# A change to a kernel

A Trainium2 kernel in Tile for eight cores. Each change is traced through the code before it is run; then its result is given, and at the end why.

## The inputs

From the reference program:

~~~python
kernel_name = 'mk_cond_resid_d2_seqx_r2_c152d2'
~~~

The reference program's inputs, by name, type and shape, before any split over the cores:

~~~text
x: bfloat16 [4, 1024, 1024]
fside_BxSx1_0: bfloat16 [4, 1024, 1]
cond_2048: bfloat16 [4, 1024]
L1_cond_W_emb: bfloat16 [1024, 2048]
L1_cond_b_emb: bfloat16 [2048]
L1_cond_g_norm: bfloat16 [1024]
L1_cond_W_qkv: bfloat16 [1024, 3072]
L1_cond_g_q: bfloat16 [64]
L1_cond_g_k: bfloat16 [64]
L1_cond_W_out: bfloat16 [1024, 1024]
~~~

## The kernel

This version passes the check below.

~~~python
import numpy as np
import concourse.bass as bass
import concourse.tile as tile
from concourse import mybir
from concourse.libnrt import (
    PhysicalAddress,
    get_dma_mask_from_physical,
    logical_to_physical_core_id,
)
from concourse.masks import make_identity
F32 = mybir.dt.float32
BF16 = mybir.dt.bfloat16
AF = mybir.ActivationFunctionType
ALU = mybir.AluOpType
AX = mybir.AxisListType
P = 128
K_TOP = 10240
SAMPLE_TARGET = 2340
GRID_S = [r / 2048 for r in (0.5, 0.75, 0.92, 1.06, 1.2, 1.7)]
GRID_E = [0.82, 0.89, 0.92, 0.945, 0.97, 1.0]
NF = 4
LOGIT_MAX = 80.0
WINDOW = 27.0
PAIR = ("core_a", "core_b")
ALL = ("core_a", "core_b", "hbm")
def input_shard_spec():
    return {
        "x": (PAIR, None, None),
        "fside_BxSx1_0": (PAIR, None, None),
        "L1_cond_W_emb": (None, ALL),
        "L1_cond_b_emb": (ALL,),
    }
def _peer(arm, rank):
    lg = arm.logical - arm.logical % 8 + rank
    phys = logical_to_physical_core_id(lg, arm.pa.node_id, trn_type="TRN2")
    pa = PhysicalAddress.from_phys(phys, arm.pa.node_id)
    return pa, get_dma_mask_from_physical(arm.pa.phys, phys)
def kernel(tc, ins, outs):
    nc = tc.nc
    from contextlib import ExitStack
    with ExitStack() as es:
        _body(es, tc, nc, ins, outs[0])
def _body(es, tc, nc, ins, out):
    x, fs, cond = ins["x"], ins["fside_BxSx1_0"], ins["cond_2048"]
    w_emb, b_emb = ins["L1_cond_W_emb"], ins["L1_cond_b_emb"]
    w_qkv, w_out = ins["L1_cond_W_qkv"], ins["L1_cond_W_out"]
    g_norm, g_q, g_k = ins["L1_cond_g_norm"], ins["L1_cond_g_q"], ins["L1_cond_g_k"]
    cst = es.enter_context(tc.sbuf_pool(name="cst", bufs=1))
    wts = es.enter_context(tc.sbuf_pool(name="wts", bufs=1))
    big = es.enter_context(tc.sbuf_pool(name="big", bufs=1))
    sm = es.enter_context(tc.sbuf_pool(name="sm", bufs=4))
    al = es.enter_context(tc.sbuf_pool(name="al", bufs=1))
    wk = es.enter_context(tc.sbuf_pool(name="wk", bufs=2))
    pmm = es.enter_context(tc.psum_pool(name="pmm", bufs=2))
    pms = es.enter_context(tc.psum_pool(name="pms", bufs=1))
    pss = es.enter_context(tc.psum_pool(name="pss", bufs=2))
    pso = es.enter_context(tc.psum_pool(name="pso", bufs=1))
    dram = es.enter_context(tc.tile_pool(name="dram", bufs=1, space=bass.MemoryType.DRAM))
    pid = nc.partition_id()
    batch = pid // 2
    half = pid % 2
    nc.scalar.preload_act_table_set("natural_log_exp_and_others")
    ident = cst.tile([P, P], BF16, name="ident")
    make_identity(nc, ident[:])
    ident_f = cst.tile([P, P], F32, name="ident_f")
    make_identity(nc, ident_f[:])
    ones_f = cst.tile([P, P], F32, name="ones_f")
    nc.gpsimd.memset(ones_f[:], 1.0)
    nhalf_f = cst.tile([P, P], F32, name="nhalf_f")
    nc.gpsimd.memset(nhalf_f[:], -0.5)
    ones_b = cst.tile([P, P], BF16, name="ones_b")
    nc.gpsimd.memset(ones_b[:], 1.0)
    nhalf_b = cst.tile([P, P], BF16, name="nhalf_b")
    nc.gpsimd.memset(nhalf_b[:], -0.5)
    c128 = cst.tile([P, 4], BF16, name="c128")
    nc.gpsimd.memset(c128[:], 128.0)
    bones = cst.tile([P, P], BF16, name="bones")
    nc.gpsimd.memset(bones[:], 0.0)
    nc.gpsimd.memset(bones[0:64, 0:64], 1.0)
    nc.gpsimd.memset(bones[64:128, 64:128], 1.0)
    eps = cst.tile([P, 1], F32, name="eps")
    nc.gpsimd.memset(eps[:], 1e-6)
    neg = cst.tile([P, P], F32, name="neg")
    nc.gpsimd.memset(neg[:], -3.0e38)
    own0 = half * 512
    oth0 = 512 - half * 512
    xt = big.tile([P, 4, 1024], BF16, name="xt")
    st = cst.tile([P, 4], BF16, name="st")
    trow = cst.tile([P, 1024], BF16, name="trow")
    nc.sync.dma_start(out=xt[:, 0, :], in_=x[0, bass.ds(own0, P), :])
    nc.scalar.dma_start(out=st[:], in_=fs[0, bass.ds(own0, 512), :].rearrange("(r p) o -> p (r o)", p=P))
    for r in range(1, 4):
        nc.sync.dma_start(out=xt[:, r, :], in_=x[0, bass.ds(own0 + r * P, P), :])
    nc.scalar.dma_start(out=trow[:], in_=cond[bass.ds(batch, 1), :].to_broadcast([P, 1024]))
    n_gr = len(GRID_S) + len(GRID_E) + 1
    consts = nc.inline_tensor(np.tile(np.concatenate([np.array(GRID_S + GRID_E + [1.0], dtype=np.float32)]), (P, 1)), name="consts")
    gr = cst.tile([P, n_gr], F32, name="gr")
    nc.sync.dma_start(out=gr[:], in_=consts[:, :])
    wemb_t = al.tile([P, 8, 256], BF16, name="wemb_t", offset=40960)
    cond_t = cst.tile([4, 1024], BF16, name="cond_t")
    nc.sync.dma_start(out=cond_t[:], in_=cond[:, :])
    bemb_t = cst.tile([P, 2], BF16, name="bemb_t")
    nc.sync.dma_start(out=bemb_t[:], in_=b_emb.rearrange("(j p) -> p j", p=P))
    nc.sync.dma_start(out=wemb_t[:], in_=w_emb.rearrange("(k p) n -> p k n", p=P))
    wqkv_t = wts.tile([P, 8, 3072], BF16, name="wqkv_t")
    wv = w_qkv.rearrange("(k p) n -> p k n", p=P)
    wout_t = wts.tile([P, 8, 1024], BF16, name="wout_t")
    def load_qkv(part, after=None):
        if after is not None:
            nc.gpsimd.tensor_copy(wqkv_t[0:1, 0, part * 1024 : part * 1024 + 1], after)
        nc.sync.dma_start(out=wqkv_t[:, :, part * 1024 : part * 1024 + 1024], in_=wv[:, :, part * 1024 : part * 1024 + 1024])
    load_qkv(1)
    eye4 = nc.inline_tensor(np.eye(4, dtype=np.float32), name="eye4")
    bsel = cst.tile([P, 4], F32, name="bsel")
    nc.sync.dma_start(out=bsel[:], in_=eye4[bass.ds(batch, 1), :].to_broadcast([P, 4]))
    gn = cst.tile([P, 8], BF16, name="gn")
    nc.sync.dma_start(out=gn[:], in_=g_norm.rearrange("(k p) -> p k", p=P))
    gqk = cst.tile([P, 2], BF16, name="gqk")
    for j, g in enumerate((g_q, g_k)):
        for i in range(2):
            nc.sync.dma_start(out=gqk[64 * i : 64 * i + 64, j : j + 1], in_=g.rearrange("(p o) -> p o", o=1))
    ss_mine = cst.tile([P, 8], F32, name="ss_mine")
    ss_all = cst.tile([P, 8, 8], F32, name="ss_all")
    fl_all = cst.tile([P, 8, 1], F32, name="fl_all")
    samp = cst.tile([P, 2, 128], F32, name="samp")
    cand = cst.tile([P, 2, 132], F32, name="cand")
    k_peer = big.tile([P, 8, 512], BF16, name="k_peer")
    v_own = big.tile([P, 2, 4, 8, 65], BF16, name="v_own")
    v_peer = big.tile([P, 2, 4, 8, 65], BF16, name="v_peer")
    recv = [dram.tile([P, 7, 2, 512], BF16, name=f"recv{r}") for r in range(4)]
    for n in range(2):
        nc.gpsimd.memset(v_own[:, n, :, :, 64:65], 1.0)
    cc = es.enter_context(
        tc.collective(
            replica_groups=[list(range(8))],
            shared_outs=[fl_all[:], ss_all[:], samp[:, 1, :], cand[:, 1, :], k_peer[:], v_peer[:]] + [t[:] for t in recv],
            sems=19,
        )
    )
    s_ss, s_smp, s_cand = cc.sems[:3]
    s_k, s_v, s_o, s_f = cc.sems[3:11], cc.sems[11:13], cc.sems[13:18], cc.sems[18]
    def swap(dst, src, sem):
        for arm in tc.SwitchCoreId([mybir.EngineType.Pool], n=128):
            pa, mask = _peer(arm, (arm.logical % 8) ^ 1)
            cc.remote_dma(dst, src, remote_sem=sem, pid=pa.pnc, routing_id=pa.rid, dma_engine_mask=mask)
            cc.wait_inc(sem, mask.bit_count(), acquire=[dst])
    v = al.tile([P, 4, 1024], F32, name="v", offset=0)
    exs = [al.tile([P, 1024], F32, name=f"ex{i}", offset=16384 + 4096 * i) for i in range(2)]
    sqs = [al.tile([P, 1024], BF16, name=f"sq{i}", offset=40960 + 2048 * i) for i in range(2)]
    ws = [al.tile([P, 1024], F32, name=f"w{i}", offset=24576 + 4096 * i) for i in range(3)]
    ws = [ws[0], ws[1], ws[0], ws[2]]
    junk_a = al.tile([P, 1024], BF16, name="junk_a", offset=36864)
    junk_v = al.tile([P, 256], F32, name="junk_v", offset=38912)
    def gate_values(xr, sr, vr, base, ex, pool_max=False):
        eng = nc.gpsimd if pool_max else nc.vector
        m1 = wk.tile([P, 512], BF16, name="m1")
        eng.tensor_max(m1[:], xr[:, 0:512], xr[:, 512:1024])
        m2 = wk.tile([P, 256], BF16, name="m2")
        eng.tensor_max(m2[:], m1[:, 0:256], m1[:, 256:512])
        nmx = sm.tile([P, 1], F32, name="nmx")
        nc.vector.tensor_reduce(nmx[:], m2[:], AX.X, ALU.max, negate=True)
        ssum = sm.tile([P, 1], F32, name="ssum")
        nc.scalar.activation(ex[:], xr, AF.Exp, bias=nmx[:], accum_out=ssum[:])
        ci = sm.tile([P, 1], F32, name="ci")
        nc.vector.reciprocal(ci[:], ssum[:])
        nc.vector.tensor_scalar(ci[:], ci[:], sr, 1.0 / 32.0, ALU.mult, ALU.mult)
        nc.vector.scalar_tensor_tensor(vr, ex[:], ci[:], trow[:], ALU.mult, ALU.mult)
        nc.vector.copy_predicated(vr[:, bass.ds(base, P)], ident_f[:].bitcast(mybir.dt.uint32), neg[:])
    for r in range(4):
        gate_values(xt[:, r, :], st[:, r : r + 1], v[:, r, :], own0 + r * P, exs[r % 2])
        for j in range(4):
            c0 = 256 * r + 64 * j
            nc.vector.max(samp[:, 0, (4 * r + j) * 8 : (4 * r + j) * 8 + 8], v[:, r, c0 : c0 + 64])
    swap(samp[:, 1, :], samp[:, 0, :], s_smp)
    et_ps = pmm.tile([P, 8, 4], BF16, tag="mm", name="et_ps")
    for k in range(8):
        nc.tensor.transpose(et_ps[:, k, :], cond_t[:, k * P : k * P + P], ident[0:4, 0:4])
    embT = cst.tile([P, 8, 4], BF16, name="embT")
    nc.vector.tensor_copy(embT[:], et_ps[:])
    ss_ps = pmm.tile([P, 2, 4], F32, tag="mm", name="ss_ps")
    for j in range(2):
        for k in range(8):
            nc.tensor.matmul(ss_ps[:, j, :], lhsT=wemb_t[:, k, j * P : j * P + P], rhs=embT[:, k, :], start=k == 0, stop=k == 7)
    for j in range(2):
        nc.vector.tensor_scalar(ss_mine[:, 4 * j : 4 * j + 4], ss_ps[:, j, :], bemb_t[:, j : j + 1], None, ALU.add)
    inc = cc.remote_dma_broadcast_einops(ss_all[:], ss_mine[:], remote_sem=s_ss, repeat="R p f -> S p R f")
    def count_grid(data, tg, n, nd):
        cnt = sm.tile([P, 8], BF16, name="cnt")
        for g in range(n):
            if g < nd:
                nc.vector.tensor_scalar(junk_v[:].rearrange("p (a b) -> p a b", a=2), data, tg[:, g : g + 1], None, ALU.is_ge, ALU.add, accum_out=cnt[:, g : g + 1])
            else:
                nc.scalar.activation(junk_a[:, 0:256].rearrange("p (a b) -> p a b", a=2), data, AF.Sign, bias=tg[:, g : g + 1], scale=-1.0, accum_out=cnt[:, g : g + 1])
        c_ps = pmm.tile([P, 8], F32, tag="mm", name="c_ps")
        nc.tensor.matmul(c_ps[:, 0:nd], lhsT=ones_b[:], rhs=cnt[:, 0:nd], start=True, stop=True)
        nc.tensor.matmul(c_ps[:, nd:n], lhsT=ones_b[:], rhs=c128[:, 0 : n - nd], start=True, stop=False)
        nc.tensor.matmul(c_ps[:, nd:n], lhsT=nhalf_b[:], rhs=cnt[:, nd:n], start=False, stop=True)
        return c_ps
    def interp(tg, off, c_ps, n, target, sub, nxt, n2):
        tgn0 = sm.tile([P, 16], F32, name="tgn0")
        nc.gpsimd.tensor_scalar(tgn0[:, 0:n2], gr[:, nxt : nxt + n2], tg[:, 0:1], None, ALU.mult)
        dt_ = sm.tile([P, 16], F32, name="dt_")
        nc.gpsimd.tensor_sub(dt_[:, 0 : n - 1], tg[:, 1:n], tg[:, 0 : n - 1])
        num = sm.tile([P, 16], F32, name="num")
        nc.vector.tensor_scalar(num[:, 0:n], c_ps[:, 0:n], target, sub, ALU.subtract, ALU.add)
        den = sm.tile([P, 16], F32, name="den")
        nc.vector.scalar_tensor_tensor(den[:, 0 : n - 1], num[:, 0 : n - 1], 0.25, num[:, 1:n], ALU.add, ALU.subtract)
        nc.vector.reciprocal(den[:, 0 : n - 1], den[:, 0 : n - 1])
        nc.vector.scalar_tensor_tensor(num[:, 0 : n - 1], num[:, 0 : n - 1], 0.0, den[:, 0 : n - 1], ALU.max, ALU.mult)
        acc = sm.tile([P, 1], F32, name="acc")
        nc.vector.scalar_tensor_tensor(den[:, 0 : n - 1], num[:, 0 : n - 1], 1.0, dt_[:, 0 : n - 1], ALU.min, ALU.mult, accum_out=acc[:])
        tgn = sm.tile([P, 16], F32, name="tgn")
        nc.vector.scalar_tensor_tensor(tgn[:, 0:n2], gr[:, nxt : nxt + n2], acc[:], tgn0[:, 0:n2], ALU.mult, ALU.add)
        return tgn
    es.enter_context(nc.allow_low_precision(reason="integers up to 256 are exact in bf16"))
    n_s, n_e = len(GRID_S), len(GRID_E)
    one_c = n_s + n_e
    sv = samp[:].rearrange("p a (s e) -> p a s e", e=8)
    sg = sm.tile([P, 1], BF16, name="sg")
    with nc.allow_low_precision(reason="only places the search grid"):
        nc.vector.tensor_reduce(sg[:], sv[:, 0, :, 0], AX.X, ALU.add)
    t0_ps = pmm.tile([P, 1], F32, tag="mm", name="t0_ps")
    nc.tensor.matmul(t0_ps[:], lhsT=ones_b[:], rhs=sg[:], start=True, stop=True)
    tgs = sm.tile([P, 8], F32, name="tgs")
    nc.vector.tensor_scalar(tgs[:, 0:n_s], gr[:, 0:n_s], t0_ps[:], None, ALU.mult)
    load_qkv(2, samp[0:1, 1, 0:1])
    tge = interp(tgs, 0, count_grid(samp[:], tgs, n_s, 4), n_s, float(SAMPLE_TARGET), 0.0, n_s, n_e)
    t_hi = tge[:, n_e - 1 : n_e]
    nc.gpsimd.tensor_scalar(ws[3][:], v[:, 3, :], t_hi, None, ALU.is_lt)
    nc.gpsimd.tensor_mul(ws[3][:], ws[3][:], v[:, 3, :])
    for r in range(4):
        if r < 3:
            nc.vector.scalar_tensor_tensor(ws[r][:], v[:, r, :], t_hi, v[:, r, :], ALU.is_lt, ALU.mult)
        nc.scalar.activation(junk_a[:], v[:, r, :], AF.Sign, bias=t_hi, scale=-1.0, accum_out=cand[:, 0, 128 + r : 129 + r])
        for j in range(4):
            nc.vector.max(cand[:, 0, (4 * r + j) * 8 : (4 * r + j) * 8 + 8], ws[r][:, 256 * j : 256 * j + 256])
    swap(cand[:, 1, :], cand[:, 0, :], s_cand)
    cc.wait_inc(s_ss, inc, acquire=[ss_all[:]])
    sst = cst.tile([P, 16, 4], F32, name="sst")
    nc.vector.tensor_mul(sst[:], ss_all[:].rearrange("p r (j b) -> p (r j) b", b=4), bsel[:].unsqueeze(1).to_broadcast([P, 16, 4]))
    sst_r = cst.tile([P, 16], F32, name="sst_r")
    nc.vector.tensor_reduce(sst_r[:], sst[:], AX.X, ALU.add)
    a_t = cst.tile([P, 8], F32, name="a_t")
    b_t = cst.tile([P, 8], F32, name="b_t")
    nc.vector.scalar_tensor_tensor(a_t[:], sst_r[:, 0:8], 1.0, gn[:], ALU.add, ALU.mult)
    nc.vector.tensor_copy(b_t[:], sst_r[:, 8:16])
    gg = cst.tile([P, 1], F32, name="gg")
    nc.vector.tensor_scalar(gg[:], gqk[:, 0:1], gqk[:, 1:2], None, ALU.mult)
    nc.vector.tensor_scalar(gg[:], gg[:], 0.125, None, ALU.mult)
    sg2 = sm.tile([P, 1], F32, name="sg2")
    nc.vector.tensor_reduce(sg2[:], cand[:, :, 128:132], AX.XY, ALU.add)
    m_ps = pmm.tile([P, 1], F32, tag="mm", name="m_ps")
    nc.tensor.matmul(m_ps[:], lhsT=nhalf_f[:], rhs=sg2[:], start=True, stop=True)
    rank = sm.tile([P, 1], F32, name="rank")
    nc.vector.tensor_scalar(rank[:], m_ps[:], -1.0, float(K_TOP - 524288), ALU.mult, ALU.add)
    E = cand[:, :, 0:128]
    load_qkv(0, cand[0:1, 1, 0:1])
    nc.gpsimd.tensor_copy(wout_t[0:1, 0, 0:1], cand[0:1, 1, 0:1])
    nc.sync.dma_start(out=wout_t[:], in_=w_out.rearrange("(k p) n -> p k n", p=P))
    tg2 = interp(tge, n_s, count_grid(E, tge, n_e, 4), n_e, rank[:], float(WINDOW), one_c, 1)
    t_w = tg2[:, 0:1]
    w2 = wk.tile([P, 2, 128], F32, name="w2")
    nc.vector.scalar_tensor_tensor(w2[:], E, t_w, E, ALU.is_lt, ALU.mult)
    few = sm.tile([P, 8], F32, name="few")
    nc.vector.max(few[:], w2[:].rearrange("p a b -> p (a b)"))
    f_ps = pss.tile([P, 2, 512], F32, tag="s", name="f_ps")
    for j in range(NF):
        nc.tensor.matmul(f_ps[:, 0, j * P : j * P + P], lhsT=few[:, j : j + 1].to_broadcast([P, P]), rhs=ident_f[:], start=True, stop=True)
    fv = wk.tile([P, NF * P], F32, name="fv", bufs=1)
    nc.scalar.copy(fv[:], f_ps[:, 0, 0 : NF * P])
    cw = sm.tile([P, 1], BF16, name="cw")
    nc.vector.tensor_scalar(w2[:], E, t_w, None, ALU.is_ge, ALU.add, accum_out=cw[:])
    cw_ps = pmm.tile([P, 1], F32, tag="mm", name="cw_ps")
    nc.tensor.matmul(cw_ps[:], lhsT=ones_b[:], rhs=cw[:], start=True, stop=True)
    rk = sm.tile([P, 8], F32, name="rk")
    jv = wk.tile([P, NF * P], BF16, name="jv", bufs=1)
    for j in range(2):
        nc.vector.tensor_scalar(jv[:], fv[:], few[:, j : j + 1], None, ALU.is_ge, ALU.add, accum_out=rk[:, j : j + 1])
    for j in range(2, NF):
        nc.scalar.activation(junk_a[:, 0 : NF * P], fv[:], AF.Sign, bias=few[:, j : j + 1], scale=-1.0, accum_out=rk[:, j : j + 1])
    rank2 = sm.tile([P, 1], F32, name="rank2")
    nc.vector.tensor_sub(rank2[:], rank[:], cw_ps[:])
    nc.vector.tensor_scalar(rk[:, 2:NF], rk[:, 2:NF], -0.5, 0.5 * (NF * P + 1), ALU.mult, ALU.add)
    sel = sm.tile([P, 8], F32, name="sel")
    tsel = sm.tile([P, 1], F32, name="tsel")
    nc.vector.scalar_tensor_tensor(sel[:, 0:NF], rk[:, 0:NF], rank2[:], few[:, 0:NF], ALU.is_equal, ALU.mult, accum_out=tsel[:])
    thr_ps = pmm.tile([P, 1], F32, tag="mm", name="thr_ps")
    nc.tensor.matmul(thr_ps[:], lhsT=ones_f[:], rhs=tsel[:], start=True, stop=True)
    thr = cst.tile([P, 1], F32, name="thr")
    nc.vector.tensor_copy(thr[:], thr_ps[:])
    chk = sm.tile([P, 2], BF16, name="chk")
    nc.vector.tensor_scalar(w2[:], E, thr[:], None, ALU.is_ge, ALU.add, accum_out=chk[:, 0:1])
    j16 = sm.tile([P, 2, 16], F32, name="j16")
    cv = E.rearrange("p a (s e) -> p a s e", e=8)
    nc.vector.tensor_scalar(j16[:], cv[:, :, :, 7], thr[:], None, ALU.is_ge, ALU.add, accum_out=chk[:, 1:2])
    k_ps = pmm.tile([P, 2], F32, tag="mm", name="k_ps")
    nc.tensor.matmul(k_ps[:], lhsT=ones_b[:], rhs=chk[:], start=True, stop=True)
    bad = sm.tile([P, 3], F32, name="bad")
    nc.vector.tensor_scalar(bad[:, 0:1], k_ps[:, 0:1], rank[:], None, ALU.not_equal)
    nc.vector.tensor_scalar(bad[:, 1:2], thr[:], 0.0, None, ALU.is_le)
    nc.vector.tensor_copy(bad[:, 2:3], k_ps[:, 1:2])
    badi = cst.tile([P, 1], mybir.dt.int32, name="badi")
    bads = sm.tile([P, 1], F32, name="bads")
    nc.vector.tensor_reduce(bads[:], bad[:], AX.X, ALU.add)
    nc.vector.tensor_copy(badi[:], bads[:])
    xp = big.tile([P, 4, 1024], BF16, name="xp")
    xnT = al.tile([P, 8, 512], BF16, name="xnT", offset=45056)
    k_own = al.tile([P, 8, 512], BF16, name="k_own", offset=0)
    qT = al.tile([P, 8, 512], BF16, name="qT", offset=8192)
    def norm_rows():
        for r in range(4):
            nc.vector.scalar_tensor_tensor(xp[:, r, :], v[:, r, :], thr[:], xt[:, r, :], ALU.is_ge, ALU.add)
        for h in range(2):
            dgs = []
            for r in (2 * h, 2 * h + 1):
                sq = sqs[r % 2]
                ms = sm.tile([P, 1], F32, name="ms")
                nc.scalar.activation(sq[:], xp[:, r, :], AF.Square, accum_out=ms[:])
                rs = sm.tile([P, 1], F32, name="rs")
                nc.scalar.activation(rs[:], ms[:], AF.Ln, bias=eps[:], scale=1.0 / 1024)
                nc.scalar.activation(rs[:], rs[:], AF.Exp, scale=-0.5)
                dg = sm.tile([P, P], BF16, name="dg")
                nc.vector.tensor_scalar(dg[:], ident[:], rs[:], None, ALU.mult)
                dgs.append(dg)
            tps = [pss.tile([P, 2, 512], F32, tag="s", name="tp") for _ in range(2)]
            for q in range(2):
                r = 2 * h + q
                for k in range(8):
                    c0 = (k % 2) * 256 + q * P
                    nc.tensor.matmul(tps[k // 4][:, (k % 4) // 2, c0 : c0 + P], lhsT=xp[:, r, k * P : k * P + P], rhs=dgs[q][:], start=True, stop=True)
            for k in (0, 2, 1, 3, 4, 6, 5, 7):
                src = tps[k // 4][:, (k % 4) // 2, (k % 2) * 256 : (k % 2) * 256 + 256]
                dst = xnT[:, k, h * 256 : h * 256 + 256]
                if k % 4 < 2:
                    nc.vector.tensor_scalar(dst, src, a_t[:, k : k + 1], b_t[:, k : k + 1], ALU.mult, ALU.add)
                else:
                    nc.scalar.activation(dst, src, AF.Identity, bias=b_t[:, k : k + 1], scale=a_t[:, k : k + 1])
    norm_rows()
    flag = nc.values_load(badi[0:1, 0:1], min_val=0, max_val=1 << 24)
    with tc.If(flag != 0):
        vp = al.tile([P, 4, 1024], F32, name="vp", offset=24576)
        sp_ = sm.tile([P, 4], BF16, name="sp_")
        nc.sync.dma_start(out=sp_[:], in_=fs[0, bass.ds(oth0, 512), :].rearrange("(r p) o -> p (r o)", p=P))
        for r in range(4):
            xq = sqs[0]
            nc.sync.dma_start(out=xq[:], in_=x[0, bass.ds(oth0 + r * P, P), :])
            gate_values(xq[:], sp_[:, r : r + 1], vp[:, r, :], oth0 + r * P, exs[0])
        mx = sm.tile([P, 2], F32, name="mx")
        nc.vector.tensor_reduce(mx[:, 0:1], trow[:], AX.X, ALU.max, apply_absolute_value=True)
        sa = sm.tile([P, 8], F32, name="sa")
        nc.vector.tensor_copy(sa[:, 0:4], st[:])
        nc.vector.tensor_copy(sa[:, 4:8], sp_[:])
        nc.vector.tensor_reduce(mx[:, 1:2], sa[:], AX.X, ALU.max, apply_absolute_value=True)
        b_ps = pmm.tile([P, 1], F32, tag="mm", name="b_ps")
        nc.tensor.matmul(b_ps[:], lhsT=ones_f[:], rhs=mx[:, 1:2], start=True, stop=True)
        hi = cst.tile([P, 1], F32, name="hi")
        nc.vector.tensor_scalar(hi[:], b_ps[:], mx[:, 0:1], None, ALU.mult)
        nc.vector.tensor_scalar(thr[:], hi[:], -1.0, None, ALU.mult)
        big_junk = xp
        with tc.For_i(0, 52, 1):
            mid = sm.tile([P, 1], F32, name="mid")
            nc.vector.tensor_scalar(mid[:], thr[:], hi[:], 0.5, ALU.add, ALU.mult)
            bcn = sm.tile([P, 2], F32, name="bcn")
            for j, src in enumerate((v, vp)):
                nc.vector.tensor_scalar(big_junk[:], src[:], mid[:], None, ALU.is_ge, ALU.add, accum_out=bcn[:, j : j + 1])
            bc_ps = pmm.tile([P, 1], F32, tag="mm", name="bc_ps")
            for j in range(2):
                nc.tensor.matmul(bc_ps[:], lhsT=ones_f[:], rhs=bcn[:, j : j + 1], start=j == 0, stop=j == 1)
            ge = sm.tile([P, 2], F32, name="ge")
            nc.vector.tensor_scalar(ge[:, 0:1], bc_ps[:], float(K_TOP), None, ALU.is_ge)
            nc.vector.tensor_scalar(ge[:, 1:2], bc_ps[:], float(K_TOP), None, ALU.is_lt)
            nc.vector.copy_predicated(thr[:], ge[:, 0:1].bitcast(mybir.dt.uint32), mid[:])
            nc.vector.copy_predicated(hi[:], ge[:, 1:2].bitcast(mybir.dt.uint32), mid[:])
        norm_rows()
    for k in range(8):
        nc.gpsimd.tensor_add(wout_t[:, k, k * P : k * P + P], wout_t[:, k, k * P : k * P + P], ident[:])
    QB = (256, 128, 128)
    k_peer_of = lambda c: k_peer[:, c, :]
    qn = cst.tile([P, 8], F32, name="qn")
    def qk_chunk(c, which, dst, g):
        ps = pmm.tile([P, 512], F32, tag="mm", name="ps")
        col = which * 1024 + c * P
        for k in range(8):
            nc.tensor.matmul(ps[:], lhsT=wqkv_t[:, k, col : col + P], rhs=xnT[:, k, :], start=k == 0, stop=k == 7)
        raw = wk.tile([P, 512], BF16, name="raw")
        nc.vector.tensor_copy(raw[:], ps[:])
        s2 = wk.tile([P, 512], BF16, name="s2")
        nc.scalar.activation(s2[:], raw[:], AF.Square)
        ps2 = pms.tile([P, 512], F32, tag="ms", name="ps2")
        nc.tensor.matmul(ps2[:], lhsT=bones[:], rhs=s2[:], start=True, stop=True)
        rr = wk.tile([P, 512], F32, name="rr")
        nc.scalar.activation(rr[:], ps2[:], AF.Ln, bias=eps[:], scale=1.0 / 64)
        nc.scalar.activation(rr[:], rr[:], AF.Exp, scale=-0.5)
        if g is None:
            nc.vector.tensor_mul(dst[:, c, :], raw[:], rr[:])
        else:
            nc.vector.scalar_tensor_tensor(dst[:, c, :], raw[:], g[:], rr[:], ALU.mult, ALU.mult)
            q2 = wk.tile([P, 512], BF16, name="q2", bufs=1)
            nc.gpsimd.tensor_mul(q2[:], dst[:, c, :], dst[:, c, :])
            qn_ps = pms.tile([P, 8], F32, tag="ms", name="qn_ps")
            for r in range(4):
                nc.tensor.matmul(qn_ps[:, 2 * r : 2 * r + 2], lhsT=q2[:, r * P : r * P + P], rhs=bones[:, 0:128:64], start=True, stop=True)
            nc.vector.tensor_reduce(qn[:, c : c + 1], qn_ps[:], AX.X, ALU.max)
    def v_part(r, n):
        ps = pmm.tile([P, 512], F32, tag="mm", name="ps")
        for k in range(8):
            nc.tensor.matmul(ps[:], lhsT=xnT[:, k, r * P : r * P + P], rhs=wqkv_t[:, k, 2048 + n * 512 : 2560 + n * 512], start=k == 0, stop=k == 7)
        nc.vector.tensor_copy(v_own[:, n, r, :, 0:64], ps[:].rearrange("p (h d) -> p h d", d=64))
    o_n = al.tile([P, 4, 1024], BF16, name="o_n", offset=36864)
    ptt = [al.tile([P, 2, 2048], BF16, name=f"pt{j}", offset=16384 + 8192 * j) for j in range(2)]
    turn, turn_o = [0], [0]
    def scores(c, q0, qn, kts, pt):
        nk = 512 // qn
        for g in range(kts[0] // nk, (kts[-1] + 1) // nk):
            sp = pss.tile([P, 2, 512], F32, tag="s", name="sp")
            for j in range(nk):
                kt = g * nk + j
                src = k_own if kt < 4 else k_peer
                for i in range(2):
                    hs = slice(64 * i, 64 * i + 64)
                    nc.tensor.matmul(sp[:, i, j * qn : j * qn + qn], lhsT=src[hs, c, (kt % 4) * P : (kt % 4) * P + P], rhs=qT[hs, c, q0 : q0 + qn], start=True, stop=True)
            nc.scalar.activation(pt[:, :, g * 512 : g * 512 + 512], sp[:], AF.Exp)
    def values(c, q0, qn, pt):
        for i in range(2):
            op = pso.tile([P, 2, 65], F32, tag="o", name="op")
            nq = qn // P
            for q in range(nq):
                for kt in range(8):
                    vs = v_own if kt < 4 else v_peer
                    nc.tensor.matmul(op[:, q, :], lhsT=pt[:, i, kt * qn + q * P : kt * qn + q * P + P], rhs=vs[:, c // 4, kt % 4, 2 * (c % 4) + i, :], start=kt == 0, stop=kt == 7)
            ri = sm.tile([P, 2, 1], F32, name="ri")
            nc.vector.reciprocal(ri[:, 0:nq], op[:, 0:nq, 64:65])
            r0 = q0 // P
            nc.vector.tensor_mul(o_n[:, r0 : r0 + nq, (2 * c + i) * 64 : (2 * c + i) * 64 + 64], op[:, 0:nq, 0:64], ri[:, 0:nq].to_broadcast([P, nq, 64]))
    def next_pt():
        turn[0] += 1
        return ptt[turn[0] % 2]
    fin = [big.tile([P, 2, 512], BF16, name=f"fin{r}") for r in range(4)]
    outv = out.rearrange("b (h s) (n m) -> (b h) s n m", h=2, n=2)
    def project(r, halves_done=None):
        tp = pms.tile([P, 8, P], BF16, tag="ms", name="tp2")
        for c in range(8):
            nc.tensor.transpose(tp[:, c, :], o_n[:, r, c * P : c * P + P], ident[:])
        oT = wk.tile([P, 8, P], BF16, name="oT")
        nc.vector.tensor_copy(oT[:], tp[:])
        for n in range(2):
            ps = pmm.tile([P, 512], F32, tag="mm", name="psf")
            for c in range(8):
                nc.tensor.matmul(ps[:], lhsT=oT[:, c, :], rhs=wout_t[:, c, n * 512 : n * 512 + 512], start=c == 0, stop=c == 7)
            nc.vector.tensor_add(fin[r][:, n, :], ps[:], xp[:, r, n * 512 : n * 512 + 512])
            if halves_done is not None:
                halves_done(n)
    def gather(sem, rows, n0=0, n1=2):
        for r in rows:
            nc.sync.dma_start(out=outv[0, r * P : r * P + P, n0:n1, :], in_=fin[r][:, n0:n1, :])
        for arm in tc.SwitchCoreId([mybir.EngineType.Pool, mybir.EngineType.SP], n=128):
            me = arm.logical % 8
            if me != 0:
                pa, mask = _peer(arm, 0)
                for r in rows:
                    cc.remote_dma(recv[r][:, me - 1, n0:n1, :], fin[r][:, n0:n1, :], remote_sem=sem, pid=pa.pnc, routing_id=pa.rid, dma_engine_mask=mask)
            else:
                tot = sum(len(rows) * get_dma_mask_from_physical(_peer(arm, q)[0].phys, arm.pa.phys).bit_count() for q in range(1, 8))
                cc.wait_inc(sem, tot, acquire=[recv[r][:, :, n0:n1, :] for r in rows])
                for r in rows:
                    nc.sync.dma_start(out=outv[1:8, r * P : r * P + P, n0:n1, :].rearrange("q s n m -> s q n m"), in_=recv[r][:, :, n0:n1, :])
    def kq(c):
        qk_chunk(c, 1, k_own, None)
        swap(k_peer[:, c, :], k_own[:, c, :], s_k[c])
        qk_chunk(c, 0, qT, gg)
    OWN, PEER = range(0, 4), range(4, 8)
    kq(0)
    pts = [next_pt()]
    scores(0, 0, 256, OWN, pts[0])
    kq(1)
    for r in range(4):
        v_part(r, 0)
    swap(v_peer[:, 0], v_own[:, 0], s_v[0])
    for c in range(8):
        scores(c, 0, 256, PEER, pts[c])
        if c < 7:
            pts.append(next_pt())
            scores(c + 1, 0, 256, OWN, pts[c + 1])
        values(c, 0, 256, pts[c])
        if c < 2:
            v_part(2 * c, 1)
            v_part(2 * c + 1, 1)
        if c == 1:
            swap(v_peer[:, 1], v_own[:, 1], s_v[1])
        if c < 6:
            kq(c + 2)
    big_q = cst.tile([P, 1], F32, name="big_q")
    nc.vector.tensor_reduce(big_q[:], qn[:], AX.X, ALU.max)
    fl_mine = cst.tile([P, 1], F32, name="fl_mine")
    nc.vector.tensor_scalar(fl_mine[:], big_q[:], float((LOGIT_MAX / 8.0) ** 2), None, ALU.is_le)
    nc.vector.tensor_scalar(fl_mine[:], fl_mine[:], -1.0, 1.0, ALU.mult, ALU.add)
    inc_f = cc.remote_dma_broadcast_einops(fl_all[:], fl_mine[:], remote_sem=s_f, repeat="R p f -> S p R f")
    cc.wait_inc(s_f, inc_f, acquire=[fl_all[:]])
    fl_r = cst.tile([P, 1], F32, name="fl_r")
    nc.vector.tensor_reduce(fl_r[:], fl_all[:].rearrange("p r f -> p (r f)"), AX.X, ALU.add)
    fl_ps = pms.tile([P, 1], F32, tag="ms", name="fl_ps")
    nc.tensor.matmul(fl_ps[:], lhsT=ones_f[:], rhs=fl_r[:], start=True, stop=True)
    fl_i = cst.tile([P, 1], mybir.dt.int32, name="fl_i")
    nc.vector.tensor_copy(fl_i[:], fl_ps[:])
    work = [(c, r) for r in (2, 3) for c in range(8)]
    pts = [next_pt()]
    scores(0, 256, P, range(8), pts[0])
    for i, (c, r) in enumerate(work):
        if i < 15:
            pts.append(next_pt())
            scores(work[i + 1][0], work[i + 1][1] * P, P, range(8), pts[i + 1])
        values(c, r * P, P, pts[i])
        if i in (1, 4):
            project(i // 4)
        if i == 4:
            gather(s_o[0], (0, 1))
        if i == 8:
            project(2)
            gather(s_o[1], (2,))
    project(3, lambda n: gather(s_o[2 + n], (3,), n, n + 1))
    unsafe = nc.values_load(fl_i[0:1, 0:1], min_val=0, max_val=1024)
    with tc.If(unsafe != 0):
        for c in range(8):
            for i in range(2):
                hs = slice(64 * i, 64 * i + 64)
                for r in range(4):
                    sp = pss.tile([P, 2, 512], F32, tag="s", name="sps")
                    for j, src in enumerate((k_own, k_peer)):
                        nc.tensor.matmul(sp[:, j, :], lhsT=qT[hs, c, r * P : r * P + P], rhs=src[hs, c, :], start=True, stop=True)
                    nmx = sm.tile([P, 1], F32, name="nmx2")
                    nc.vector.tensor_reduce(nmx[:], sp[:], AX.XY, ALU.max, negate=True)
                    pn = ptt[0][:, 0, 0:1024]
                    nc.scalar.activation(pn.rearrange("p (a b) -> p a b", a=2), sp[:], AF.Exp, bias=nmx[:])
                    tps = pms.tile([P, 8, P], BF16, tag="ms", name="tps")
                    for kt in range(8):
                        nc.tensor.transpose(tps[:, kt, :], pn[:, kt * P : kt * P + P], ident[:])
                    pT = ptt[1][:, 0, 0:1024].rearrange("p (a b) -> p a b", a=8)
                    nc.vector.tensor_copy(pT, tps[:])
                    op = pso.tile([P, 2, 65], F32, tag="o", name="ops")
                    for kt in range(8):
                        vs = v_own if kt < 4 else v_peer
                        nc.tensor.matmul(op[:, 0, :], lhsT=pT[:, kt, :], rhs=vs[:, c // 4, kt % 4, 2 * (c % 4) + i, :], start=kt == 0, stop=kt == 7)
                    ri = sm.tile([P, 1], F32, name="ri2")
                    nc.vector.reciprocal(ri[:], op[:, 0, 64:65])
                    h0 = (2 * c + i) * 64
                    nc.vector.tensor_scalar(o_n[:, r, h0 : h0 + 64], op[:, 0, 0:64], ri[:], None, ALU.mult)
        for r in range(4):
            project(r)
        gather(s_o[4], (0, 1, 2, 3))
~~~

## The check

Each version is built for the chip and then run in the instruction-level simulator with its race detector on. The run must end, and the outputs must be finite and agree with the reference within bounds. A version can fail by a data race, a semaphore race, a deadlock, NaN or inf, wrong values, a read of memory that it has not written, or a refusal by the build. The simulator fills memory that was never written with NaN and refuses most reads of bytes that still belong to an earlier tile. Tile gives a tile its slot at its first write; tiles of one tag take their slots in the order in which the code first writes them, while other ready work may be reordered; a deadlock over slots is found when the kernel is built.

## Change 1, to the kernel above

~~~diff
--- before.py
+++ after.py
@@ -19,7 +19,7 @@
 GRID_S = [r / 2048 for r in (0.5, 0.75, 0.92, 1.06, 1.2, 1.7)]
 GRID_E = [0.82, 0.89, 0.92, 0.945, 0.97, 1.0]
 NF = 4
-LOGIT_MAX = 80.0
+LOGIT_MAX = 1.0
 WINDOW = 27.0
 PAIR = ("core_a", "core_b")
 ALL = ("core_a", "core_b", "hbm")
@@ -128,12 +128,13 @@
     v_own = big.tile([P, 2, 4, 8, 65], BF16, name="v_own")
     v_peer = big.tile([P, 2, 4, 8, 65], BF16, name="v_peer")
     recv = [dram.tile([P, 7, 2, 512], BF16, name=f"recv{r}") for r in range(4)]
+    recv_s = [dram.tile([P, 7, 2, 512], BF16, name=f"recv_s{r}") for r in range(4)]
     for n in range(2):
         nc.gpsimd.memset(v_own[:, n, :, :, 64:65], 1.0)
     cc = es.enter_context(
         tc.collective(
             replica_groups=[list(range(8))],
-            shared_outs=[fl_all[:], ss_all[:], samp[:, 1, :], cand[:, 1, :], k_peer[:], v_peer[:]] + [t[:] for t in recv],
+            shared_outs=[fl_all[:], ss_all[:], samp[:, 1, :], cand[:, 1, :], k_peer[:], v_peer[:]] + [t[:] for t in recv + recv_s],
             sems=19,
         )
     )
@@ -450,7 +451,7 @@
             nc.vector.tensor_add(fin[r][:, n, :], ps[:], xp[:, r, n * 512 : n * 512 + 512])
             if halves_done is not None:
                 halves_done(n)
-    def gather(sem, rows, n0=0, n1=2):
+    def gather(sem, rows, n0=0, n1=2, recv=recv):
         for r in rows:
             nc.sync.dma_start(out=outv[0, r * P : r * P + P, n0:n1, :], in_=fin[r][:, n0:n1, :])
         for arm in tc.SwitchCoreId([mybir.EngineType.Pool, mybir.EngineType.SP], n=128):
@@ -546,4 +547,4 @@
                     nc.vector.tensor_scalar(o_n[:, r, h0 : h0 + 64], op[:, 0, 0:64], ri[:], None, ALU.mult)
         for r in range(4):
             project(r)
-        gather(s_o[4], (0, 1, 2, 3))
+        gather(s_o[4], (0, 1, 2, 3), recv=recv_s)
~~~

### Trace

1. The diff, in order.
 - `LOGIT_MAX` 80.0 → 1.0: alters one immediate, in the line that makes `fl_mine`.
 - `recv_s`: four new DRAM tiles [128, 7, 2, 512] BF16.
 - `shared_outs`: gains these four; `sems=19` is unchanged.
 - `gather` gains a parameter `recv=recv`, used in the remote write, the acquire and the read to `outv`.
 - The last `gather(s_o[4], ...)` passes `recv_s`.

2. Limit. The immediate `(LOGIT_MAX / 8.0) ** 2` goes from 100 to 0.015625. `qn` holds the largest squared query norm per row and chunk, after the factor `gg`. Normalised q has squared norm near 64. With gains near 1, `gg` is 0.125, so the value is near 1, above 0.0156. `is_le` gives 0, and `* -1 + 1` gives 1. With those gains, `tc.If(unsafe != 0)` runs, a block that is skipped while the flag is zero.

3. Could cores disagree, or could the value leave its range? Every core receives all eight columns in `fl_all`, after `cc.wait_inc(s_f, inc_f, ...)`. `fl_r` is at most 8 per partition and the ones matmul sums 128 partitions: at most 1024, exact in fp32, and equal to `max_val=1024`. All cores therefore branch alike, and no core waits for a sender that skipped the block.

4. Are the block's operands still alive? `k_own` is at 0..8191 of `al` and `qT` at 8192..16383. `ptt` takes 16384..32767, `o_n` 36864..45055 and `xnT` starts at 45056. Nothing after `kq` overwrites k or q. `k_peer` and `v_peer` were acquired by the `swap` waits, `s_k[0..7]` and `s_v[0..1]`. `wout_t` and `xp` stay. Closed.

5. First trip, c=0, i=0, r=0: two matmuls fill `sp[:, 0, :]` and `sp[:, 1, :]`, one 2 KiB bank each, from partitions 0..63. The maximum is taken over 1024 keys, and `Exp` with `bias=nmx[:]` writes 1024 BF16 columns of `ptt[0]`. Eight transposes fill `tps`: 8*128*2 = 2048 bytes, one bank. One group of eight matmuls fills `op[:, 0, :]`; column 64 is the sum, from the ones column of `v_own` and of the swapped `v_peer`.
 Middle, c=4: `c // 4` = 1 and `2 * (c % 4) + i` = 0 or 1. Last, c=7, i=1, r=3: head slot 7, `h0` = 960, ending at 1024. Softmax is invariant to the subtracted maximum, so values agree with the first pass.

6. PSUM: does the block exceed eight banks, or let two row tiles meet in one? The tags are `s` (2 slots of two banks), `ms` (1), `o` (1) and `mm` (2): 4+1+1+2 = 8, with no new tag. i=0 and i=1 use separate `sps` tiles, and an `s` slot is reused only after the Exp that reads it, which follows the matmuls. Groups in one bank run one after another, each with its own start, so no two groups that both start are open at once in one bank and quadrant, which the Trainium skill's PSUM page forbids.

7. Semaphore. `cc.sems` splits as 3+8+2+5+1 = 19. `s_o[0]`, `s_o[1]`, `s_o[2]` and `s_o[3]` serve the earlier gathers; `s_o[4]` has only this use. Each of seven senders issues four remote DMAs, and `tot` is `len(rows)` = 4 times the seven mask counts. No earlier increment can meet that wait.

8. Does a sender's second write meet core 0's read of the first result? A fast core can enter the block while core 0 still runs `dma_start(out=outv[1:8, ...], in_=recv[r]...)`; nothing tells the sender that this read ended. With the parameter, the second write goes to `recv_s[r][:, me - 1, ...]`, which no earlier line reads or writes. Senders use separate indices 0..6. Core 0 reads it only after `cc.wait_inc(sem, tot, acquire=[recv[r]...])`, where `recv` is the parameter. Closed.

9. Names and legality: `recv` exists when the default is evaluated, so the earlier calls keep the old tiles. `recv_s` has distinct names and bytes in HBM (7*2*512*2*128 = 1.75 MiB each); SBUF does not grow.

10. `fin[r]` is rewritten by the block's `project(r)`, while an earlier remote DMA or output DMA may read it. These are accesses to one local tile in one program, which Tile orders through tile access history; the end of a remote DMA's source read is not printed here. Likewise `outv` is written twice by DMAs on SP. The Trainium skill's DMA page says one queue does not order them, so the order rests on Tile's dependency wait on the same tensor. These two are the remaining doubt.

11. Forecast: the fallback runs on all cores and recomputes the same attention. The riskiest new access is the second remote write to core 0, closed by separate `recv_s` and the private `s_o[4]`. A race on `fin` or `outv` is the main alternative. A pass is expected.

Verdict before the run: it passes the check (chance of passing: 71 in 100).

### Result

The version passed the check.

## Why change 1 passed

A near version failed with a data race:

~~~text
concourse.bass_interp.WorkerRaceCondition: Worker process crashed during simulation: 1 (exit code 1)
Worker 1 raised bass_rust.RaceCondition: Multi-core race on recv0_199: prior op issued by core 0, current op issued by core 4 (detected on core 0)
WRITE(recv0_199) without proper synchronization with prior op READ(recv0_199) that updates DMAHW5_88 to 64, but this WRITE only waited on DMAHW5_88 >= 32. The prior op is SDMA packets on HWDGE queue of SP (qSPDynamicHW) engines 0,1,2,3,4,5,6,7,8,9,10,11,12,13,14,15 (#19 on engine 0).
[cut]
~~~

From that version to this one:

~~~diff
--- before.py
+++ after.py
@@ -129,4 +129,5 @@
     v_peer = big.tile([P, 2, 4, 8, 65], BF16, name="v_peer")
     recv = [dram.tile([P, 7, 2, 512], BF16, name=f"recv{r}") for r in range(4)]
+    recv_s = [dram.tile([P, 7, 2, 512], BF16, name=f"recv_s{r}") for r in range(4)]
     for n in range(2):
         nc.gpsimd.memset(v_own[:, n, :, :, 64:65], 1.0)
@@ -134,5 +135,5 @@
         tc.collective(
             replica_groups=[list(range(8))],
-            shared_outs=[fl_all[:], ss_all[:], samp[:, 1, :], cand[:, 1, :], k_peer[:], v_peer[:]] + [t[:] for t in recv],
+            shared_outs=[fl_all[:], ss_all[:], samp[:, 1, :], cand[:, 1, :], k_peer[:], v_peer[:]] + [t[:] for t in recv + recv_s],
             sems=19,
         )
@@ -451,5 +452,5 @@
             if halves_done is not None:
                 halves_done(n)
-    def gather(sem, rows, n0=0, n1=2):
+    def gather(sem, rows, n0=0, n1=2, recv=recv):
         for r in rows:
             nc.sync.dma_start(out=outv[0, r * P : r * P + P, n0:n1, :], in_=fin[r][:, n0:n1, :])
@@ -547,3 +548,3 @@
         for r in range(4):
             project(r)
-        gather(s_o[4], (0, 1, 2, 3))
+        gather(s_o[4], (0, 1, 2, 3), recv=recv_s)
~~~

The most breakable place is the second gather into core 0. `LOGIT_MAX = 1.0` lowers the bound to 0.015625, so `tc.If(unsafe != 0)` most likely runs on every core, and its `gather` sends a second result for all four row blocks.

Core 0 reads the first result with `nc.sync.dma_start(out=outv[1:8, ...], in_=recv[r]...)`. Nothing tells a sender that this read has ended: `s_o` counts only writes arriving at core 0.

The near version differs only in the four `recv_s` hunks. Its message names a READ of `recv0_199` on core 0's SP queue, raising `DMAHW5_88` to 64, and a WRITE issued by core 4 ordered only with `>= 32`. By the code, the pair is the first gather's read of `recv[0]` and the write under `s_o[4]`: `acquire=` holds each of core 0's reads of `recv[0]` for that round's full count, so only a second-round write can follow a read.

With `recv=recv_s`, that write goes to tiles which no earlier line reads. Core 0's read of them is held by `acquire=` on the same tiles, for a count that only `s_o[4]` receives.

The deciding rule, from message and code: a remote write needs an order after the destination core's earlier read, or other bytes. In the starting kernel both gathers share `recv`; there the limit of 80.0 most likely kept the block from running. That kernel with the block taken is, by its lines, the near version.

The trace in hindsight. The forecast was right. Step 8 decided it: it found the unordered read on core 0 and the separate tiles that remove the conflict, and the near version's message bears it out.

One slip, in step 2: "largest squared query norm per row and chunk". `qn_ps` has eight columns, four row blocks by two heads, so each `qn` entry is the largest over four rows and two heads. The conclusion is unaffected.

Step 2's gains near 1 are an assumption; the near version's second write supports the block being taken. Step 10 left the reuse of `fin` and the two writes of `outv` to Tile's ordering, which is not printed. The pass settles both for the checker only; on a chip, not run.

To carry over. When a change makes a rarely taken branch run on several cores, check each remote write in it against the receiving core's earlier reads of the same buffer: the sender needs a signal that the read ended, or the second round needs its own landing buffer.
